# A change to a kernel

A Trainium2 kernel in raw Bass. Each change is traced through the code before it is run; then its result is given, and at the end why.

## The inputs

The reference program's inputs, by name, type and shape:

~~~text
x: float32 [32, 256, 128]
adj: float32 [32, 256, 256]
L0_gnn_w_se: float32 [3, 128]
L0_gnn_b_se: float32 [3]
L0_gnn_conv1_w: float32 [128, 128, 1]
L0_gnn_bn1_g: float32 [128]
L0_gnn_bn1_b: float32 [128]
L0_gnn_bn1_m: float32 [128]
L0_gnn_bn1_v: float32 [128]
L0_gnn_conv2_w: float32 [128, 128, 17]
L0_gnn_bn2_g: float32 [128]
L0_gnn_bn2_b: float32 [128]
L0_gnn_bn2_m: float32 [128]
L0_gnn_bn2_v: float32 [128]
L0_gnn_w_msg: float32 [128, 128]
L0_gnn_b_msg: float32 [128]
L0_gnn_w_ih: float32 [384, 256]
L0_gnn_b_ih: float32 [384]
L0_gnn_w_hh: float32 [384, 128]
L0_gnn_b_hh: float32 [384]
~~~

## The kernel

This version passes the check below. Parts that the changes do not touch are left out, as marked.

~~~python
from contextlib import ExitStack
import numpy as np
import concourse.bass as bass
from concourse import mybir
ALU = mybir.AluOpType
ACT = mybir.ActivationFunctionType
F32 = mybir.dt.float32
F32R = mybir.dt.float32r
P = 128
B = 32
N = 256
TAPS = 17
PAD = 8
EPS = 1e-5
GB = 8
NG = B // GB
C = GB * N
PH = 4
NI = N // PH
J = (N + 2 * PAD) // PH
JP = PAD // PH
CH = 512
NC = C // CH
MB = N // P
NB = CH // P
TG = TAPS // 4
SL = GB * J
QS = SL // NC
STACK = 20
D2, D3, H3, F0, F1, F2, F3, E1, E3 = range(9)
NS = 9
S01, S02, S13, S23, S0123 = range(4, 9)
NSUM = 5
PRODUCTS = [
    (H3, S0123, True), (D2, S02, True), (D3, S13, False),
    (E1, S01, True), (F0, 0, True), (F1, 1, False),
    (E3, S23, False), (F2, 2, False), (F3, 3, False),
]
NP = len(PRODUCTS)
G1, G2, B1, B2, M1, M2, V1, V2, BIR, BIZ, BHR, BHZ, BHN, BIN = range(14)
KAL, KCL, KAR, KCR, KNL, KNR, KNM = range(14, 21)
SEL, IDN = 21, 21 + P
NCST = 21 + 2 * P
ISD1, ISD2, SC1, SC2, SH1, SH2, TM1, TM2, BR, BZ, BH, BSE, BL, BRR, NSC2 = range(15)
NVEC = 15
W1, WMSG, HHR, HHZ, HHN, ICR, ICZ, ICN, IMR, IMZ, IMN = range(11)
NW = 11
NF = 3
SM = 3 + NF * P
ZW = 224
def build(nc, xt_d, xn_d, adj_d, wsm_d, wcv_d, cst_d, bmsg_d, bse_d, selb_d, out_d):
    with ExitStack() as ctx:
        def sb(name, shape, dt=F32):
            return ctx.enter_context(nc.sbuf_tensor(name, shape, dt))
        def sem(name):
            return ctx.enter_context(nc.semaphore(name))
        x = sb("x", [P, C])
        xs = sb("xs", [P, 2, CH])
        x_hi, x_lo = sb("x_hi", [P, C], F32R), sb("x_lo", [P, C], F32R)
        xn = sb("xn", [P, C // P, P])
        adj = sb("adj", [P, 2, 2, MB, N])
        H = sb("H", [P, PH, SL])
        EF = sb("EF", [P, 2, 10, QS])
        V_hi, V_lo = sb("V_hi", [P, NS, SL], F32R), sb("V_lo", [P, NS, SL], F32R)
        cw_hi = sb("cw_hi", [P, TAPS + NSUM * TG, P], F32R)
        cw_lo = sb("cw_lo", [P, TAPS + NSUM * TG, P], F32R)
        w_hl = sb("w_hl", [P, 2, NW, P], F32R)
        w_hi, w_lo = w_hl[:, 0], w_hl[:, 1]
        z_hi, z_lo = sb("z_hi", [P, ZW], F32R), sb("z_lo", [P, ZW], F32R)
        last_tap = sb("last_tap", [P, 1, P])
        cst = sb("cst", [P, NCST])
        vec = sb("vec", [P, NVEC])
        selb = sb("selb", [3, P])
        bse = sb("bse", [3, 1])
        bmsg = sb("bmsg", [2, P])
        bmsg_r = sb("bmsg_r", [2, P], F32R)
        ones_r = sb("ones_r", [2, P], F32R)
        L, R = sb("L", [P, 2, N], F32R), sb("R", [P, 2, N], F32R)
        msg = sb("msg", [P, 2, MB, P])
        m_hi, m_lo = sb("m_hi", [P, C], F32R), sb("m_lo", [P, C], F32R)
        c_hi, c_lo = sb("c_hi", [P, C], F32R), sb("c_lo", [P, C], F32R)
        r, z, hn = sb("r", [P, 2, CH]), sb("z", [P, 2, CH]), sb("hn", [P, 2, CH])
        stats = sb("stats", [P, C // P, 6])
        mv = sb("mv", [P, C // P, 2])
        rstd = sb("rstd", [P, C // P])
        pconst = sb("pconst", [P, 4])
        A = r
        VL, VR = z, hn
        ef = EF[:, :, :, :].rearrange("p u a b -> p (u a b)")
        P1_first = xs
        P1_later = ef[:, 2 * CH:4 * CH].rearrange("p (c n) -> p c n", c=2)
        S_later = [ef[:, (j % 2) * CH:(j % 2 + 1) * CH] for j in range(3)]
        S_first = [x[:, CH:2 * CH], ef[:, SL:SL + CH], ef[:, 0:CH]]
        E_all = ef[:, 0:4 * SL].rearrange("p (c j) -> p c j", c=4)
        F_one = ef[:, 4 * SL:5 * SL]
        w_first = hn[:, 1, 0:SM]
        w_rest = adj[:, 1, :, :, :].rearrange("p b m n -> p (b m n)")[:, 0:(NW - NF) * P]
        taps = xn
        tapsum = [x[:, i * CH:(i + 1) * CH].rearrange("p (g o) -> p g o", g=TG) for i in range(4)]
        tapsum.append(r[:, 0, :].rearrange("p (g o) -> p g o", g=TG))
        x_first = r
        bank = [ctx.enter_context(nc.psum_tensor(f"bank{i}", [P, CH], F32)) for i in range(8)]
        conv1_bank = nmp_bank = [bank[0], bank[1]]
        u_bank, dist_bank, msg_bank = [bank[2], bank[4]], [bank[3], bank[4]], bank[5]
        r_bank, z_bank, in_bank, hn_bank = bank[2], bank[3], bank[4], bank[5]
        conv2_bank = turn_bank = [bank[6], bank[7]]
        x_loaded = [sem(f"x_loaded{k}") for k in range(NC)]
# ... lines 108 to 113 left out
        small_loaded = [sem("small_loaded0"), sem("small_loaded1")]
        pconst_ready, eps_added, pool_step = sem("pconst_ready"), sem("eps_added"), sem("pool_step")
        vec_ready, bse_spread, setup_step = sem("vec_ready"), sem("bse_spread"), sem("setup_step")
        whi_ready, small_ready, gatesw_ready = sem("whi_ready"), sem("small_ready"), sem("gatesw_ready")
        tapsum_ready, cwhi_ready, cw_ready = sem("tapsum_ready"), sem("cwhi_ready"), sem("cw_ready")
        xhi_ready, x_ready = sem("xhi_ready"), sem("x_ready")
        conv1_done, h_ready = sem("conv1_done"), sem("h_ready")
        u_done, sq_ready, usum_done = sem("u_done"), sem("sq_ready"), sem("usum_done")
        lrhi_ready, lr_ready = sem("lrhi_ready"), sem("lr_ready")
        msg_done, msg_half = sem("msg_done"), sem("msg_half")
        msg_summed, msg_ready = sem("msg_summed"), sem("msg_ready")
        dist_done, exp_ready, a_ready = sem("dist_done"), sem("exp_ready"), sem("a_ready")
        nmp_done, mhi_ready, m_ready = sem("nmp_done"), sem("mhi_ready"), sem("m_ready")
        d_ready, vahi_ready, va_ready = sem("d_ready"), sem("vahi_ready"), sem("va_ready")
        e_ready, ef_ready, vbhi_ready, vb_ready = sem("e_ready"), sem("ef_ready"), sem("vbhi_ready"), sem("vb_ready")
        sum23_ready = sem("sum23_ready")
        slot_diff, slot_hi, slot_lo = sem("slot_diff"), sem("slot_hi"), sem("slot_lo")
        conv2_done, s_ready, prod_used = sem("conv2_done"), sem("s_ready"), sem("prod_used")
        t_step, t_ready, chi_ready, c_ready = sem("t_step"), sem("t_ready"), sem("chi_ready"), sem("c_ready")
        gx_done, rhn_done, in_done, z_done = sem("gx_done"), sem("rhn_done"), sem("in_done"), sem("z_done")
        r_ready, hn_ready, z_ready, n_ready = sem("r_ready"), sem("hn_ready"), sem("z_ready"), sem("n_ready")
        gated_ready, narg_ready, diff_ready, f_ready = (
            sem("gated_ready"), sem("narg_ready"), sem("diff_ready"), sem("f_ready"))
        turn_done, y_ready = sem("turn_done"), sem("y_ready")
        stats_ready, mv_ready, rstd_ready, out_ready = (
            sem("stats_ready"), sem("mv_ready"), sem("rstd_ready"), sem("out_ready"))
        block = ctx.enter_context(nc.Block())
        def chunk(t, k):
            return t[:, k * CH:(k + 1) * CH]
        def nodes(t, b, mb):
            return t[:, b * N + mb * P:b * N + (mb + 1) * P]
        def part(t, s, k):
            return t[:, s, k * QS:(k + 1) * QS]
        def phase(t, c):
            return t[:, :].rearrange("p (b c i) -> p c b i", b=GB, c=PH)[:, c]
        def inner(c):
            return H[:, c, :].rearrange("p (b j) -> p b j", b=GB)[:, :, JP:JP + NI]
        def grid(t):
            return t.rearrange("p (b i) -> p b i", b=GB)
        def odd_e(k):
            return EF[:, k % 2, 0:4, :].rearrange("p (a two) j -> p a two j", two=2)[:, :, 1, :]
        def f32(ap):
            return ap.bitcast(F32)
        @block.sync
        def _(sp):
            def load_x(g, k):
                sp.dma_start(chunk(x, k), xt_d[g, :, k * CH:(k + 1) * CH]).then_inc(x_loaded[k], 16)
            def load_xs(g, k):
                sp.dma_start(xs[:, k % 2], xt_d[g, :, k * CH:(k + 1) * CH]).then_inc(xs_loaded[k % 2], 16)
            def load_xn(g, k):
                sp.dma_start(xn[:, NB * k:NB * k + NB, :],
                             xn_d[g, :, NB * k:NB * k + NB, :]).then_inc(xn_loaded[k], 16)
            def load_adj(g, pair):
                sp.dma_start(adj[:, pair % 2], adj_d[g, pair]).then_inc(adj_loaded[pair % 2], 16)
            def store(g, k):
                sp.wait_ge(out_ready, 4 * g + k + 1)
                sp.dma_start(out_d[g, :, NB * k:NB * k + NB, :],
                             xn[:, NB * k:NB * k + NB, :]).then_inc(out_stored[k], 16)
            def adj_rest(g):
                for pair in range(2, 4):
                    sp.wait_ge(a_ready, 8 * g + 2 * pair - 2)
                    load_adj(g, pair)
            sp.dma_start(w_first, wsm_d[:, 0:SM]).then_inc(small_loaded[0], 16)
            load_xs(0, 0)
            sp.dma_start(cst[:, :], cst_d[:, :]).then_inc(cst_loaded, 16)
            load_xs(0, 1)
            sp.dma_start(bse[:, :], bse_d[:, :]).then_inc(bias_loaded, 16)
            sp.dma_start(selb[:, :], selb_d[:, :]).then_inc(bias_loaded, 16)
            sp.dma_start(bmsg[:, :], bmsg_d[:, :]).then_inc(bias_loaded, 16)
            for k in (2, 3):
                sp.dma_start(x_first[:, k - 2], xt_d[0, :, k * CH:(k + 1) * CH]).then_inc(x_first_loaded[k - 2], 16)
            sp.dma_start(taps[:, :, :], wcv_d[:, 0:TAPS - 1, :]).then_inc(taps_loaded, 16)
            sp.dma_start(last_tap[:, :, :], wcv_d[:, TAPS - 1:TAPS, :]).then_inc(taps_loaded, 16)
            load_adj(0, 0)
            sp.dma_start(w_rest, wsm_d[:, SM:]).then_inc(small_loaded[1], 16)
            sp.wait_ge(gatesw_ready, 1)
            load_adj(0, 1)
            sp.wait_ge(sum23_ready, 1)
            for k in range(NC):
                load_x(0, k)
            adj_rest(0)
            sp.wait_ge(cw_ready, NP - 1)
            for k in range(NC):
                load_xn(0, k)
            with sp.Fori(0, NG - 1) as g:
                sp.wait_ge(t_ready, 4)
                for s in range(2):
                    sp.wait_ge(x_ready, 4 * g + s + 3)
                    load_xs(g + 1, s)
                    sp.wait_ge(a_ready, 8 * g + 2 * s + 6)
                    load_adj(g + 1, s)
                for k in range(NC):
                    if k < 2:
                        sp.wait_ge(x_ready, 4 * g + k + 5)
                        load_xs(g + 1, k + 2)
                    sp.wait_ge(diff_ready, 4 * g + k + 1)
                    load_x(g + 1, k)
                adj_rest(g + 1)
                for k in range(NC):
                    store(g, k)
                for k in range(NC):
                    sp.wait_ge(out_stored[k], 16 * g + 16)
                    load_xn(g + 1, k)
            for k in range(NC):
                store(NG - 1, k)
            for k in range(NC):
                sp.wait_ge(out_stored[k], 16 * NG)
        @block.tensor
        def _(pe):
            def mm(out, lhs, rhs, start=False, stop=False):
                return nc.tensor.matmul(out, lhs, rhs, start=start, stop=stop, skip_group_check=True)
            def three(out, w_h, w_l, v_h, v_l, start, stop):
                mm(out, w_h, v_h, start=start)
                mm(out, w_h, v_l)
                return mm(out, w_l, v_h, stop=stop)
            def conv1(g, k):
                pe.wait_ge(x_ready, 4 * g + k + 1)
                if k >= 2:
                    pe.wait_ge(h_ready, 4 * g + k - 1)
                three(conv1_bank[k % 2][:, :], w_hi[:, W1, :], w_lo[:, W1, :], chunk(x_hi, k), chunk(x_lo, k),
                      True, True).then_inc(conv1_done, 1)
            def u_rows(g, q):
                pe.wait_ge(x_ready, 4 * g + 2 * q + 2)
                for i in range(4):
                    b = 4 * q + i
                    s = slice(96 - 32 * i, ZW - 32 * i)
                    last = three(u_bank[q][:, 0:N], z_hi[:, s], z_lo[:, s], x_hi[:, b * N:(b + 1) * N],
                                 x_lo[:, b * N:(b + 1) * N], i == 0, False)
                last.then_inc(u_done, 1)
            def u_squares(g, q):
                pe.wait_ge(sq_ready, 2 * g + q + 1)
                mm(u_bank[q][:, 0:N], cst[:, SEL:SEL + P], VL[:, q, 0:N], stop=True).then_inc(usum_done, 1)
            def messages(g, b):
                if b >= 1:
                    pe.wait_ge(msg_summed, 8 * g + b)
                pe.wait_ge(x_ready, 4 * g + b // 2 + 1)
                rows = bmsg_r[:, :].rearrange("p (o d) -> p o d", o=1).broadcast_to([2, MB, P])
                halves = msg_bank[:, :].rearrange("p (m h d) -> p m h d", m=MB, h=2)
                for mb in range(MB):
                    mm(halves[:, mb], nodes(x_hi, b, mb), w_hl[:, :, WMSG, :], start=(mb == 0))
                    mm(halves[:, mb, 0], nodes(x_lo, b, mb), w_hi[:, WMSG, :])
                mm(halves[:, :, 0], ones_r[:, :], rows, stop=True).then_inc(msg_done, 1)
            def distances(g, b):
                q, i = b // 4, b % 4
                pe.wait_ge(lr_ready, 2 * g + q + 1)
                if b >= 2:
                    pe.wait_ge(exp_ready, 8 * g + b - 1)
                elif b == 1:
                    pe.wait_ge(lrhi_ready, 2 * g + 2)
                rows = slice(32 * i, 32 * i + STACK)
                for mb in range(MB):
                    last = mm(dist_bank[b % 2][:, mb * N:(mb + 1) * N], L[rows, q, mb * P:(mb + 1) * P],
                              R[rows, q, :], start=True, stop=True)
                last.then_inc(dist_done, 1)
            def gather(g, b):
                pair = b // 2
                pe.wait_ge(msg_ready, 8 * g + b + 1)
                pe.wait_ge(a_ready, 8 * g + b + 1)
                if b % 2 == 0:
                    if pair < 2:
                        pe.wait_ge(h_ready, 4 * g + pair + 3)
                    else:
                        pe.wait_ge(m_ready, 4 * g + pair - 1)
                for mb in range(MB):
                    last = mm(nmp_bank[pair % 2][:, (b % 2) * N:(b % 2 + 1) * N], msg[:, b % 2, mb, :],
                              A[:, b % 2, mb * N:(mb + 1) * N], start=(mb == 0), stop=(mb == MB - 1))
                last.then_inc(nmp_done, 1)
            def conv2(g, n, first):
# ... lines 282 to 290 left out
                elif first:
                    pe.wait_ge(cw_ready, n + 1 if n < 6 else n)
                if not first and n < 2:
                    pe.wait_ge(y_ready, 4 * g + n - 1)
# ... lines 295 to 327 left out
            def gates(g, k):
                xk, mk, ck = ((chunk(a, k), chunk(b, k)) for a, b in ((x_hi, x_lo), (m_hi, m_lo), (c_hi, c_lo)))
                def part(out, w, v, start=False, stop=False):
                    return three(out[:, :], w_hi[:, w, :], w_lo[:, w, :], v[0], v[1], start, stop)
                if k >= 1:
# ... lines 333 to 337 left out
                if k >= 1:
                    pe.wait_ge(z_ready, 4 * g + k)
                part(z_bank, HHZ, xk, start=True).then_inc(gx_done, 1)
                if k == 0:
                    pe.wait_ge(m_ready, 4 * g + 4)
                part(r_bank, IMR, mk)
                if k >= 1:
                    part(r_bank, ICR, ck, stop=True).then_inc(rhn_done, 1)
                part(z_bank, IMZ, mk)
                if k >= 1:
                    pe.wait_ge(narg_ready, 4 * g + k)
                part(in_bank, IMN, mk, start=True)
                if k == 0:
                    pe.wait_ge(c_ready, 4 * g + 4)
                    part(r_bank, ICR, ck, stop=True).then_inc(rhn_done, 1)
                part(in_bank, ICN, ck, stop=True).then_inc(in_done, 1)
                part(z_bank, ICZ, ck, stop=True).then_inc(z_done, 1)
            def turn(g, k):
                pe.wait_ge(f_ready, 4 * g + k + 1)
                if k >= 2:
                    pe.wait_ge(y_ready, 4 * g + k - 1)
                for j in range(NB):
                    last = nc.tensor.transpose(turn_bank[k % 2][:, j * P:(j + 1) * P],
                                               r[:, k % 2, j * P:(j + 1) * P], cst[:, IDN:IDN + P])
                last.then_inc(turn_done, 1)
            def gru_stage(g, last):
                for k in range(NC):
                    gates(g, k)
                    if k >= 1:
                        turn(g, k - 1)
                    if not last:
                        conv1(g + 1, k)
                if last:
                    turn(g, NC - 1)
# ... lines 372 to 384 left out
        def _(act):
            def v(c):
                return vec[:, c:c + 1]
            def split_x(g, k, first):
                if first and k >= 2:
                    act.wait_ge(x_first_loaded[k - 2], 16)
                    src = x_first[:, k - 2]
                else:
                    act.wait_ge(xs_loaded[k % 2], 32 * g + 16 * (k // 2) + (16 if first else 0))
                    src = xs[:, k % 2]
                if not first:
                    act.wait_ge(gx_done, 4 * g + k - 3)
                nc.scalar.activation(chunk(x_hi, k), src, ACT.Copy).then_inc(xhi_ready, 1)
            def relu1(g, k):
                act.wait_ge(conv1_done, 4 * g + k + 1)
                src = conv1_bank[k % 2][:, :].rearrange("p (b c i) -> p b c i", b=2, c=PH)
                dst = H[:, :, :].rearrange("p c (b j) -> p b c j", b=GB)[:, 2 * k:2 * k + 2, :, JP:JP + NI]
                nc.scalar.activation(dst, src, ACT.Relu, bias=v(SH1), scale=v(SC1)).then_inc(h_ready, 1)
            def squares(g, q, first):
                act.wait_ge(u_done, 2 * g + q + 1)
                if first:
                    act.wait_ge(small_ready, 3)
                nc.scalar.activation(VL[:, q, 0:N], u_bank[q][:, 0:N], ACT.Square, bias=v(BSE)).then_inc(sq_ready, 1)
            def operands(g, q):
                act.wait_ge(usum_done, 2 * g + q + 1)
                u = u_bank[q][:, 0:N]
                for dst in (VL[:, q, 0:N], L[:, q, :]):
                    nc.scalar.activation(dst, u, ACT.Identity, bias=v(BL), scale=cst[:, KAL:KAL + 1])
                for dst in (VR[:, q, 0:N], R[:, q, :]):
                    last = nc.scalar.activation(dst, u, ACT.Identity, bias=v(BRR), scale=cst[:, KAR:KAR + 1])
                last.then_inc(lrhi_ready, 1)
            def message_half(g, b):
                act.wait_ge(msg_done, 8 * g + b + 1)
                if b >= 2:
                    act.wait_ge(nmp_done, 8 * g + b - 1)
                t = msg_bank[:, :].rearrange("p (m h d) -> p m h d", m=MB, h=2)
                nc.scalar.activation(msg[:, b % 2], t[:, :, 1], ACT.Copy).then_inc(msg_half, 1)
            def message(g, b):
                act.wait_ge(msg_summed, 8 * g + b + 1)
                nc.scalar.activation(msg[:, b % 2], msg[:, b % 2], ACT.Relu).then_inc(msg_ready, 1)
            def weights(g, b):
                act.wait_ge(dist_done, 8 * g + b + 1)
                nc.scalar.activation(A[:, b % 2, :], dist_bank[b % 2][:, :], ACT.Exp).then_inc(exp_ready, 1)
            def sums_hi(g, pair):
                act.wait_ge(nmp_done, 8 * g + 2 * pair + 2)
                nc.scalar.activation(chunk(m_hi, pair), nmp_bank[pair % 2][:, :], ACT.Copy).then_inc(mhi_ready, 1)
            def early_hi(g, k):
                act.wait_ge(h_ready, 4 * g + k + 1)
                nc.scalar.activation(part(V_hi, H3, k), part(H, 3, k), ACT.Copy)
                act.wait_ge(d_ready, 4 * g + k + 1)
                nc.scalar.activation(V_hi[:, D2:D3 + 1, k * QS:(k + 1) * QS], EF[:, k % 2, 8:10, :],
                                     ACT.Copy).then_inc(vahi_ready, 1)
            def slot_high(slot, src, n):
                act.wait_ge(slot_diff, n)
                nc.scalar.activation(V_hi[:, slot, :], src, ACT.Copy).then_inc(slot_hi, 1)
            def late_hi(g, k):
                act.wait_ge(ef_ready, 4 * g + k - 3)
                nc.scalar.activation(V_hi[:, F0:F3 + 1, k * QS:(k + 1) * QS], EF[:, k % 2, 4:8, :], ACT.Copy)
                nc.scalar.activation(V_hi[:, E1:E3 + 1, k * QS:(k + 1) * QS], odd_e(k), ACT.Copy).then_inc(vbhi_ready, 1)
            def shared(g, j, first):
                act.wait_ge(conv2_done, NP * g + 3 * j + 1)
                if j == 2:
                    act.wait_ge(prod_used, 6 * g + 2)
                if first:
                    act.wait_ge(*((cw_ready, 2), (slot_diff, 4), (slot_lo, 6))[j])
                elif j == 0:
                    act.wait_ge(vb_ready, 4 * g - 1)
                nc.scalar.activation((S_first if first else S_later)[j], conv2_bank[(3 * j) % 2][:, :], ACT.Identity,
                                     bias=(v(SH2) if j == 0 else 0.0), scale=v(SC2)).then_inc(s_ready, 1)
            def relu2(g, c):
                act.wait_ge(t_ready, 4 * g + c + 1)
                nc.scalar.activation(phase(c_hi, c), inner(c), ACT.Relu).then_inc(chi_ready, 1)
            def mix_head(g):
                squares(g, 0, False)
                message_half(g, 0)
                act.wait_ge(f_ready, 4 * g)
                squares(g, 1, False)
                operands(g, 0)
                message(g, 0)
                operands(g, 1)
            def mix_stage(g, first):
                for n in range(NP):
                    if n == 0 and first:
                        slot_high(E1, E_all[:, 1], 1)
                        shared(g, 0, first)
# ... lines 470 to 474 left out
                    elif n == 0:
                        late_hi(g, 2)
                        late_hi(g, 3)
                        weights(g, 0)
                        shared(g, 0, first)
                    elif n % 3 == 0 and n < NP:
                        shared(g, n // 3, first)
                    if n in (5, 6, 8):
                        relu2(g, {5: 0, 6: 1, 8: 2}[n])
                    if 1 <= n < GB:
                        message_half(g, n)
                        weights(g, n)
                        message(g, n)
                    if n in (2, 4, 6, 8):
                        sums_hi(g, n // 2 - 1)
                    if first and n == 1:
                        taps_hi()
                        slot_high(F1, F_one, 3)
                    if first and n == 2:
                        slot_high(E3, E_all[:, 3], 3)
                        slot_high(F2, F_one, 4)
                    if first and n == 3:
                        slot_high(F3, F_one, 5)
                relu2(g, 3)
            def gru_stage(g, last):
                for k in range(NC):
                    if not last:
                        split_x(g + 1, k, False)
                    act.wait_ge(rhn_done, 4 * g + k + 1)
                    nc.scalar.activation(r[:, k % 2, :], r_bank[:, :], ACT.Tanh, bias=v(BR), scale=0.5).then_inc(r_ready, 1)
                    nc.scalar.activation(hn[:, k % 2, :], hn_bank[:, :], ACT.Identity, bias=v(BH),
                                         scale=0.5).then_inc(hn_ready, 1)
                    if not last and k in (1, 2):
                        late_hi(g + 1, k - 1)
                    act.wait_ge(z_done, 4 * g + k + 1)
                    nc.scalar.activation(z[:, k % 2, :], z_bank[:, :], ACT.Tanh, bias=v(BZ), scale=0.5).then_inc(z_ready, 1)
                    if not last:
                        relu1(g + 1, k)
                    act.wait_ge(narg_ready, 4 * g + k + 1)
                    nc.scalar.activation(hn[:, k % 2, :], hn[:, k % 2, :], ACT.Tanh,
                                         bias=cst[:, BIN:BIN + 1]).then_inc(n_ready, 1)
                    if not last:
                        early_hi(g + 1, k)
            act.wait_ge(small_loaded[0], 16)
            nc.scalar.activation(w_hi[:, 0:NF, :], w_first[:, 3:SM].rearrange("p (a b) -> p a b", b=P),
                                 ACT.Copy).then_inc(whi_ready, 1)
            for k in range(NC):
                split_x(0, k, True)
            act.wait_ge(vec_ready, 1)
            sums = cw_hi[:, TAPS:, :].rearrange("p (s g) o -> p s g o", g=TG)
            def sum_hi(s):
                nc.scalar.activation(sums[:, s], tapsum[s], ACT.Copy).then_inc(cwhi_ready, 1)
            def taps_hi():
                nc.scalar.activation(cw_hi[:, 0:TAPS - 1, :], taps[:, :, :], ACT.Copy).then_inc(cwhi_ready, 1)
            def gates_hi():
                act.wait_ge(small_loaded[1], 16)
                nc.scalar.activation(w_hi[:, NF:, :], w_rest.rearrange("p (a b) -> p a b", b=P),
                                     ACT.Copy).then_inc(whi_ready, 1)
            relu1(0, 0)
            for k in range(1, NC):
                relu1(0, k)
                early_hi(0, k - 1)
            early_hi(0, NC - 1)
            act.wait_ge(taps_loaded, 32)
            nc.scalar.activation(cw_hi[:, TAPS - 1:TAPS, :], last_tap[:, :, :], ACT.Copy).then_inc(cwhi_ready, 1)
# ... lines 540 to 549 left out
            sum_hi(2)
            mix_stage(0, True)
            with act.Fori(0, NG - 1) as g:
                gru_stage(g, False)
                mix_head(g + 1)
                mix_stage(g + 1, False)
            gru_stage(NG - 1, True)
        @block.gpsimd
        def _(pool):
            def rsqrt(dst, src, eps, n):
                shape = [P, dst.shape[1]]
                nc.gpsimd.tensor_tensor(dst, src, eps.broadcast_to(shape), ALU.add).then_inc(eps_added, 1)
                pool.wait_ge(eps_added, n)
                return nc.gpsimd.tensor_tensor(dst, dst, pconst[:, 2:3].broadcast_to(shape), ALU.pow)
            def pair(t, c):
                return t[:, c:c + 2]
            steps = [0]
            def step(dst, a, b, op):
                nc.gpsimd.tensor_tensor(dst, a, b, op).then_inc(pool_step, 1)
                steps[0] += 1
                pool.wait_ge(pool_step, steps[0])
            for c, value in enumerate((EPS, 4.0 * EPS, -0.5, 0.5)):
                nc.gpsimd.memset(pconst[:, c:c + 1], value).then_inc(pconst_ready, 1)
            pool.wait_ge(pconst_ready, 4)
            pool.wait_ge(cst_loaded, 16)
            rsqrt(pair(vec, ISD1), pair(cst, V1), pconst[:, 0:1], 1).then_inc(eps_added, 1)
            pool.wait_ge(eps_added, 2)
            step(pair(vec, SC1), pair(vec, ISD1), pair(cst, G1), ALU.mult)
            step(pair(vec, TM1), pair(vec, SC1), pair(cst, M1), ALU.mult)
            step(pair(vec, SH1), pair(cst, B1), pair(vec, TM1), ALU.subtract)
            half_c = pconst[:, 3:4]
            step(pair(vec, TM1), pair(cst, BIR), pair(cst, BHR), ALU.add)
            step(pair(vec, BR), pair(vec, TM1), half_c.broadcast_to([P, 2]), ALU.mult)
            nc.gpsimd.tensor_tensor(vec[:, BH:BH + 1], cst[:, BHN:BHN + 1], half_c, ALU.mult).then_inc(vec_ready, 1)
            with pool.Fori(0, NG) as g:
                for k in range(NC):
                    pool.wait_ge(mv_ready, 4 * g + k + 1)
                    rsqrt(rstd[:, NB * k:NB * k + NB], mv[:, NB * k:NB * k + NB, 1], pconst[:, 1:2],
                          4 * g + k + 3).then_inc(rstd_ready, 1)
        @block.vector
        def _(dve):
            steps = [0]
            def step(ins):
                steps[0] += 1
                ins.then_inc(setup_step, 1)
                dve.wait_ge(setup_step, steps[0])
            def v(c):
                return vec[:, c:c + 1]
            def con(c, n=P):
                return cst[0:n, c:c + 1]
            TT, TS, STT = nc.vector.tensor_tensor, nc.vector.tensor_scalar, nc.vector.scalar_tensor_tensor
            def setup_small():
                rows = H[:, :, :].rearrange("p c (b j) -> p (c b) j", b=GB)
                nc.vector.memset(rows[:, :, 0:JP], 0.0)
                nc.vector.memset(rows[:, :, JP + NI:J], 0.0)
                nc.vector.memset(f32(z_hi[:, :]), 0.0)
                nc.vector.memset(f32(ones_r[:, :]), 1.0)
                step(nc.vector.memset(f32(z_lo[:, :]), 0.0))
                dve.wait_ge(whi_ready, 1)
                TT(w_lo[:, 0:NF, :], w_first[:, 3:SM].rearrange("p (a b) -> p a b", b=P), f32(w_hi[:, 0:NF, :]),
                   ALU.subtract).then_inc(small_ready, 1)
            def setup_distance():
                ws = w_first[:, 0:3].rearrange("p (o s) -> p o s", o=1).broadcast_to([P, 4, 3])
                zh, zl = (t[:, 96:116].rearrange("p (q s) -> p q s", q=4)[:, :, 0:3] for t in (z_hi, z_lo))
                nc.vector.tensor_copy(zh, ws)
                dve.wait_ge(bias_loaded, 48)
                step(nc.vector.tensor_copy(bmsg_r[:, :], bmsg[:, :]))
                TT(zl, ws, f32(zh), ALU.subtract)
                dve.wait_ge(cst_loaded, 16)
                STT(bmsg_r[:, :], f32(bmsg_r[:, :]), con(KNM, 2), bmsg[:, :], ALU.mult,
                    ALU.add).then_inc(small_ready, 1)
            def setup_bias():
                dve.wait_ge(bse_spread, 1)
                step(nc.vector.tensor_copy(v(BSE), bank[7][:, 0:1]))
                dve.wait_ge(vec_ready, 1)
                STT(v(BL), v(BSE), con(KAL), con(KCL), ALU.mult, ALU.add)
                STT(v(BRR), v(BSE), con(KAR), con(KCR), ALU.mult, ALU.add)
                TS(v(NSC2), v(SC2), -1.0, None, ALU.mult).then_inc(small_ready, 1)
            def setup_sum(i, a, b):
                t = taps[:, :, :].rearrange("p (g k) o -> p g k o", k=4)
                return TT(tapsum[i], t[:, :, a, :], t[:, :, b, :], ALU.add)
            def setup_gates_lo():
                dve.wait_ge(whi_ready, 2)
                TT(w_lo[:, NF:, :], w_rest.rearrange("p (a b) -> p a b", b=P), f32(w_hi[:, NF:, :]),
                   ALU.subtract).then_inc(gatesw_ready, 1)
            lo_sums, hi_sums = (c[:, TAPS:, :].rearrange("p (s g) o -> p s g o", g=TG) for c in (cw_lo, cw_hi))
            def setup_sum_lo(s, n):
                dve.wait_ge(cwhi_ready, n)
                return TT(lo_sums[:, s], tapsum[s], f32(hi_sums[:, s]), ALU.subtract)
            def setup_last_tap_lo(n):
                dve.wait_ge(cwhi_ready, n)
                return TT(cw_lo[:, TAPS - 1:TAPS, :], last_tap[:, :, :], f32(cw_hi[:, TAPS - 1:TAPS, :]),
                          ALU.subtract)
            def setup_taps_lo(f, n):
                dve.wait_ge(cwhi_ready, n)
                dst, src, hi = (t[:, 0:TAPS - 1, :].rearrange("p (g k) o -> p g k o", k=4)[:, :, f]
                                for t in (cw_lo, taps, cw_hi))
                return TT(dst, src, f32(hi), ALU.subtract)
            def split_x(g, k, first):
                dve.wait_ge(xhi_ready, 4 * g + k + 1)
                src = x_first[:, k - 2] if first and k >= 2 else xs[:, k % 2]
                TT(chunk(x_lo, k), src, f32(chunk(x_hi, k)), ALU.subtract).then_inc(x_ready, 1)
            def shifted(a, n, q):
                flat = H[:, :, :].rearrange("p a b -> p (a b)")
                at = a * SL + q * QS + 1
                return flat[:, at:at + n * SL].rearrange("p (a b) -> p a b", a=n)[:, :, 0:QS]
            def early_differences(g, k):
                dve.wait_ge(h_ready, 4 * g + k + 1)
                TT(EF[:, k % 2, 8, :], part(H, 2, k), part(H, 3, k), ALU.subtract)
                TT(EF[:, k % 2, 9, :], part(H, 3, k), shifted(0, 1, k)[:, 0], ALU.subtract).then_inc(d_ready, 1)
            def early_lo(g, k):
                cols = slice(k * QS, (k + 1) * QS)
                dve.wait_ge(vahi_ready, 4 * g + k + 1)
                TT(part(V_lo, H3, k), part(H, 3, k), f32(part(V_hi, H3, k)), ALU.subtract)
                TT(V_lo[:, D2:D3 + 1, cols], EF[:, k % 2, 8:10, :], f32(V_hi[:, D2:D3 + 1, cols]),
                   ALU.subtract).then_inc(va_ready, 1)
            def slots_e_low():
                TT(E_all[:, 0:2], H[:, 0:2, :], H[:, 2:4, :], ALU.subtract)
            def slots_e_high():
                flat = H[:, :, :].rearrange("p a b -> p (a b)")
                TT(E_all[:, 2:4], H[:, 2:4, :], flat[:, 1:2 * SL + 1].rearrange("p (a b) -> p a b", a=2),
                   ALU.subtract).then_inc(slot_diff, 1)
            def slot_f(c, used):
                dve.wait_ge(slot_lo if used else slot_diff, used or 1)
                nxt = E_all[:, c + 1] if c < 3 else ef[:, 1:SL + 1]
                TT(F_one, E_all[:, c], nxt, ALU.subtract).then_inc(slot_diff, 1)
            def slot_low(slot, src, n):
                dve.wait_ge(slot_hi, n)
                TT(V_lo[:, slot, :], src, f32(V_hi[:, slot, :]), ALU.subtract).then_inc(slot_lo, 1)
            def late_differences_e(g, k):
                cols = slice(k * QS, (k + 1) * QS)
                TT(EF[:, k % 2, 0:2, :], H[:, 0:2, cols], H[:, 2:4, cols], ALU.subtract)
                TT(EF[:, k % 2, 2:4, :], H[:, 2:4, cols], shifted(0, 2, k), ALU.subtract).then_inc(e_ready, 1)
            def late_differences_f(g, k):
                dve.wait_ge(e_ready, 4 * g + k - 3)
                first_e = EF[:, k % 2, :, :].rearrange("p a b -> p (a b)")[:, 1:QS + 1]
                TT(EF[:, k % 2, 7, :], EF[:, k % 2, 3, :], first_e, ALU.subtract)
                TT(EF[:, k % 2, 4:7, :], EF[:, k % 2, 0:3, :], EF[:, k % 2, 1:4, :], ALU.subtract).then_inc(ef_ready, 1)
            def late_lo(g, k):
                cols = slice(k * QS, (k + 1) * QS)
                dve.wait_ge(vbhi_ready, 4 * g + k - 3)
                TT(V_lo[:, F0:F3 + 1, cols], EF[:, k % 2, 4:8, :], f32(V_hi[:, F0:F3 + 1, cols]), ALU.subtract)
                TT(V_lo[:, E1:E3 + 1, cols], odd_e(k), f32(V_hi[:, E1:E3 + 1, cols]),
                   ALU.subtract).then_inc(vb_ready, 1)
            def operands(g, q):
                dve.wait_ge(lrhi_ready, 2 * g + q + 1)
                STT(L[:, q, :], f32(L[:, q, :]), con(KNL), VL[:, q, 0:N], ALU.mult, ALU.add)
                STT(R[:, q, :], f32(R[:, q, :]), con(KNR), VR[:, q, 0:N], ALU.mult, ALU.add).then_inc(lr_ready, 1)
            def mask(g, b):
                if b % 2 == 0:
                    dve.wait_ge(adj_loaded[b // 2 % 2], 32 * g + 16 * (b // 4) + 16)
                dve.wait_ge(exp_ready, 8 * g + b + 1)
                TT(A[:, b % 2, :], A[:, b % 2, :], adj[:, b // 2 % 2, b % 2].rearrange("p m n -> p (m n)"),
                   ALU.mult).then_inc(a_ready, 1)
            def message_sum(g, b):
                dve.wait_ge(msg_half, 8 * g + b + 1)
                t = msg_bank[:, :].rearrange("p (m h d) -> p m h d", m=MB, h=2)
                TT(msg[:, b % 2], t[:, :, 0], msg[:, b % 2], ALU.add).then_inc(msg_summed, 1)
            def sums_lo(g, pair):
                dve.wait_ge(mhi_ready, 4 * g + pair + 1)
                TT(chunk(m_lo, pair), nmp_bank[pair % 2][:, :], f32(chunk(m_hi, pair)),
                   ALU.subtract).then_inc(m_ready, 1)
            def product(g, j, side, first):
                n = 3 * j + 1 + side
                dve.wait_ge(s_ready, 3 * g + j + 1)
                dve.wait_ge(conv2_done, NP * g + n + 1)
                if j == 0 and side == 0 and not first:
                    dve.wait_ge(vb_ready, 4 * g)
                P1 = P1_first if first else P1_later
                dst = grid(P1[:, side, :]) if j == 0 else inner(2 * (j - 1) + side)
                STT(dst, grid(conv2_bank[n % 2][:, :]), v(NSC2 if side else SC2), grid((S_first if first else S_later)[j]), ALU.mult,
                    ALU.add).then_inc(prod_used, 1)
            def conv_sum(g, c, first):
                j, side = 1 + c // 2, c % 2
                t, p1 = inner(c), grid((P1_first if first else P1_later)[:, side, :])
                dve.wait_ge(prod_used, 6 * g + 2 * j + side + 1)
                if c < 2:
                    TT(t, p1, t, ALU.add).then_inc(t_step, 1)
                    dve.wait_ge(t_step, 4 * g + 2 * c + 1)
                    TT(t, t, phase(x, c), ALU.add).then_inc(t_ready, 1)
                    TT(p1, p1, phase(x, c + 2), ALU.add).then_inc(t_step, 1)
                else:
                    dve.wait_ge(t_step, 4 * g + 2 * (c - 2) + 2)
                    TT(t, p1, t, ALU.subtract).then_inc(t_ready, 1)
            def conv_lo(g, c):
                dve.wait_ge(chi_ready, 4 * g + c + 1)
                STT(phase(c_lo, c), inner(c), 0.0, f32(phase(c_hi, c)), ALU.max, ALU.subtract).then_inc(c_ready, 1)
            def rows(k):
                return xn[:, NB * k:NB * k + NB, :]
            def residual(g, k):
                dve.wait_ge(turn_done, 4 * g + k + 1)
                dve.wait_ge(xn_loaded[k], 16 * g + 16)
                STT(rows(k), rows(k), 4.0, turn_bank[k % 2][:, :].rearrange("p (a d) -> p a d", a=NB), ALU.mult,
                    ALU.add).then_inc(y_ready, 1)
            def norm_stats(g, k):
                dve.wait_ge(y_ready, 4 * g + k + 1)
                for j in range(NB):
                    last = nc.vector.bn_stats(stats[:, NB * k + j, :], rows(k)[:, j, :])
                last.then_inc(stats_ready, 1)
            def norm_mean(k):
                for j in range(NB * k, NB * k + NB):
                    last = nc.vector.bn_aggr(mv[:, j, :], stats[:, j, :])
                last.then_inc(mv_ready, 1)
            def normalise(g, k):
                dve.wait_ge(rstd_ready, 4 * g + k + 1)
                for j in range(NB):
                    y, n = rows(k)[:, j, :], NB * k + j
                    last = TS(y, y, mv[:, n, 0:1], rstd[:, n:n + 1], ALU.subtract, ALU.mult)
                last.then_inc(out_ready, 1)
            def mix_stage(g, prev):
                def norm(what, *args):
                    if prev is not None:
                        what(*args)
                def stats_done(k):
                    norm(lambda: dve.wait_ge(stats_ready, 4 * prev + k + 1))
                first = prev is None
                def late_differences(k):
                    late_differences_e(g, k)
                    late_differences_f(g, k)
# ... lines 769 to 860 left out
            def gru_stage(g, last):
                for k in range(NC):
                    rk, zk, hk = r[:, k % 2, :], z[:, k % 2, :], hn[:, k % 2, :]
                    if not last and k == 0:
                        split_x(g + 1, 0, False)
                    dve.wait_ge(r_ready, 4 * g + k + 1)
                    dve.wait_ge(hn_ready, 4 * g + k + 1)
                    STT(hk, rk, 1.0, hk, ALU.add, ALU.mult).then_inc(gated_ready, 1)
                    if not last and k in (1, 2):
                        late_lo(g + 1, k - 1)
                    dve.wait_ge(gated_ready, 4 * g + k + 1)
                    dve.wait_ge(in_done, 4 * g + k + 1)
                    TT(hk, hk, in_bank[:, :], ALU.add).then_inc(narg_ready, 1)
                    if k >= 1:
                        residual(g, k - 1)
                    if not last:
                        early_differences(g + 1, k)
                    dve.wait_ge(n_ready, 4 * g + k + 1)
                    TT(rk, chunk(x, k), hk, ALU.subtract).then_inc(diff_ready, 1)
                    if not last and k < 2:
                        late_differences_e(g + 1, k)
                    dve.wait_ge(diff_ready, 4 * g + k + 1)
                    dve.wait_ge(z_ready, 4 * g + k + 1)
                    STT(rk, zk, -1.0, rk, ALU.add, ALU.mult).then_inc(f_ready, 1)
                    if last and k >= 1:
                        norm_stats(g, k - 1)
                        dve.wait_ge(stats_ready, 4 * g + k)
                        if k < NC - 1:
                            norm_mean(k - 1)
                        if k == 2:
                            normalise(g, 0)
                    if not last:
                        if k < 2:
                            late_differences_f(g + 1, k)
                        if k < NC - 1:
                            split_x(g + 1, k + 1, False)
                        early_lo(g + 1, k)
                if last:
                    residual(g, NC - 1)
                    norm_mean(NC - 2)
                    norm_stats(g, NC - 1)
                    dve.wait_ge(stats_ready, 4 * g + NC)
                    norm_mean(NC - 1)
                    for k in range(1, NC):
                        normalise(g, k)
            setup_small()
            split_x(0, 0, True)
            split_x(0, 1, True)
            setup_distance()
            split_x(0, 2, True)
            split_x(0, 3, True)
            early_differences(0, 0)
            setup_bias()
            early_differences(0, 1)
            early_lo(0, 0)
            dve.wait_ge(va_ready, 1)
            early_differences(0, 2)
            early_lo(0, 1)
            dve.wait_ge(taps_loaded, 32)
            setup_sum(0, 0, 1)
            dve.wait_ge(va_ready, 2)
            early_differences(0, 3)
            early_lo(0, 2)
            step(setup_sum(3, 2, 3))
            TT(tapsum[4], tapsum[0], tapsum[3], ALU.add).then_inc(tapsum_ready, 1)
            early_lo(0, 3)
# ... lines 927 to 931 left out
            mix_stage(0, None)
            with dve.Fori(0, NG - 1) as g:
                gru_stage(g, False)
                mix_stage(g + 1, g)
            gru_stage(NG - 1, True)
def constants():
    con = np.zeros((P, 7), np.float32)
# ... lines 939 to 953 left out
    return con, sel, selb, np.eye(P, dtype=np.float32)
def kernel(**inputs):
    import concourse.bacc as bacc
    from concourse.bass_utils import run_bass_kernel_spmd
    a = {k.replace("L0_gnn_", ""): np.asarray(v) for k, v in inputs.items()}
# ... lines 959 to 983 left out
    drams = [nc.dram_tensor(k, v.shape, F32, kind="ExternalInput").ap() for k, v in arrays.items()]
    out = nc.dram_tensor("out_dram", (NG, P, C // P, P), F32, kind="ExternalOutput").ap()
# ... lines 986 to 990 left out
~~~

## The check

Each version is built for the chip and then run in the instruction-level simulator with its race detector on. The run must end, and the outputs must be finite and agree with the reference within bounds. A version can fail by a data race, a semaphore race, a deadlock, NaN or inf, wrong values, a read of memory that it has not written, or a refusal by the build. The simulator fills memory that was never written with NaN and refuses most reads of bytes that still belong to an earlier tile. The race detector takes semaphore waits and drains, with what follows from them, as order. Queue order serves between TensorE's matmuls and transposes, except in the row-tile case below; on another engine it does not order a compute instruction's write after an earlier compute instruction's read, whatever the distance. It also counts as data races, when nothing orders them, two engines on one PSUM bank and 32-partition quadrant, reads included; two matmuls from different row tiles of one tiling mode into one bank and quadrant; and two Pool instructions in which different Q7 cores both read or both write the same 16 partitions, the cores being counted from each operand's start partition. A wait on an engine's compute instruction covers its earlier compute instructions. Most reads of SBUF or PSUM bytes last written under another tensor's name are refused, padding included.

## Change 1, to the kernel above

~~~diff
--- before.py
+++ after.py
@@ -83,7 +83,8 @@
         stats = sb("stats", [P, C // P, 6])
         mv = sb("mv", [P, C // P, 2])
         rstd = sb("rstd", [P, C // P])
-        pconst = sb("pconst", [P, 4])
+        shift = sb("shift", [P, C // P])
+        pconst = sb("pconst", [P, 5])
         A = r
         VL, VR = z, hn
         ef = EF[:, :, :, :].rearrange("p u a b -> p (u a b)")
@@ -134,6 +135,7 @@
         r_ready, hn_ready, z_ready, n_ready = sem("r_ready"), sem("hn_ready"), sem("z_ready"), sem("n_ready")
         gated_ready, narg_ready, diff_ready, f_ready = (
             sem("gated_ready"), sem("narg_ready"), sem("diff_ready"), sem("f_ready"))
+        shift_ready, half_ready, act_out_ready = sem("shift_ready"), sem("half_ready"), sem("act_out_ready")
         turn_done, y_ready = sem("turn_done"), sem("y_ready")
         stats_ready, mv_ready, rstd_ready, out_ready = (
             sem("stats_ready"), sem("mv_ready"), sem("rstd_ready"), sem("out_ready"))
@@ -165,14 +167,16 @@
                              xn_d[g, :, NB * k:NB * k + NB, :]).then_inc(xn_loaded[k], 16)
             def load_adj(g, pair):
                 sp.dma_start(adj[:, pair % 2], adj_d[g, pair]).then_inc(adj_loaded[pair % 2], 16)
-            def store(g, k):
-                sp.wait_ge(out_ready, 4 * g + k + 1)
+            def store(g, k, by_act=False):
+                if by_act:
+                    sp.wait_ge(act_out_ready, k)
+                else:
+                    sp.wait_ge(out_ready, 4 * g + k + 1)
                 sp.dma_start(out_d[g, :, NB * k:NB * k + NB, :],
                              xn[:, NB * k:NB * k + NB, :]).then_inc(out_stored[k], 16)
-            def adj_rest(g):
-                for pair in range(2, 4):
-                    sp.wait_ge(a_ready, 8 * g + 2 * pair - 2)
-                    load_adj(g, pair)
+            def load_adj_late(g, pair):
+                sp.wait_ge(a_ready, 8 * g + 2 * pair - 2)
+                load_adj(g, pair)
             sp.dma_start(w_first, wsm_d[:, 0:SM]).then_inc(small_loaded[0], 16)
             load_xs(0, 0)
             sp.dma_start(cst[:, :], cst_d[:, :]).then_inc(cst_loaded, 16)
@@ -188,10 +192,11 @@
             sp.dma_start(w_rest, wsm_d[:, SM:]).then_inc(small_loaded[1], 16)
             sp.wait_ge(gatesw_ready, 1)
             load_adj(0, 1)
+            load_adj_late(0, 2)
             sp.wait_ge(sum23_ready, 1)
             for k in range(NC):
                 load_x(0, k)
-            adj_rest(0)
+            load_adj_late(0, 3)
             sp.wait_ge(cw_ready, NP - 1)
             for k in range(NC):
                 load_xn(0, k)
@@ -208,14 +213,17 @@
                         load_xs(g + 1, k + 2)
                     sp.wait_ge(diff_ready, 4 * g + k + 1)
                     load_x(g + 1, k)
-                adj_rest(g + 1)
+                for pair in range(2, 4):
+                    load_adj_late(g + 1, pair)
                 for k in range(NC):
                     store(g, k)
                 for k in range(NC):
                     sp.wait_ge(out_stored[k], 16 * g + 16)
                     load_xn(g + 1, k)
             for k in range(NC):
-                store(NG - 1, k)
+                if k == NC - 1:
+                    sp.wait_ge(half_ready, 1)
+                store(NG - 1, k, k >= 1)
             for k in range(NC):
                 sp.wait_ge(out_stored[k], 16 * NG)
         @block.tensor
@@ -496,6 +504,12 @@
                     if first and n == 3:
                         slot_high(F3, F_one, 5)
                 relu2(g, 3)
+            def normalise(k, first_row):
+                act.wait_ge(shift_ready, k)
+                for j in range(NB * k + first_row, NB * k + NB):
+                    last = nc.scalar.activation(xn[:, j, :], xn[:, j, :], ACT.Identity, bias=shift[:, j:j + 1],
+                                                scale=rstd[:, j:j + 1])
+                last.then_inc(act_out_ready, 1)
             def gru_stage(g, last):
                 for k in range(NC):
                     if not last:
@@ -515,6 +529,10 @@
                                          bias=cst[:, BIN:BIN + 1]).then_inc(n_ready, 1)
                     if not last:
                         early_hi(g + 1, k)
+                if last:
+                    normalise(1, 0)
+                    normalise(2, 0)
+                    normalise(3, 2)
             act.wait_ge(small_loaded[0], 16)
             nc.scalar.activation(w_hi[:, 0:NF, :], w_first[:, 3:SM].rearrange("p (a b) -> p a b", b=P),
                                  ACT.Copy).then_inc(whi_ready, 1)
@@ -568,9 +586,9 @@
                 nc.gpsimd.tensor_tensor(dst, a, b, op).then_inc(pool_step, 1)
                 steps[0] += 1
                 pool.wait_ge(pool_step, steps[0])
-            for c, value in enumerate((EPS, 4.0 * EPS, -0.5, 0.5)):
+            for c, value in enumerate((EPS, 4.0 * EPS, -0.5, 0.5, -1.0)):
                 nc.gpsimd.memset(pconst[:, c:c + 1], value).then_inc(pconst_ready, 1)
-            pool.wait_ge(pconst_ready, 4)
+            pool.wait_ge(pconst_ready, 5)
             pool.wait_ge(cst_loaded, 16)
             rsqrt(pair(vec, ISD1), pair(cst, V1), pconst[:, 0:1], 1).then_inc(eps_added, 1)
             pool.wait_ge(eps_added, 2)
@@ -581,11 +599,21 @@
             step(pair(vec, TM1), pair(cst, BIR), pair(cst, BHR), ALU.add)
             step(pair(vec, BR), pair(vec, TM1), half_c.broadcast_to([P, 2]), ALU.mult)
             nc.gpsimd.tensor_tensor(vec[:, BH:BH + 1], cst[:, BHN:BHN + 1], half_c, ALU.mult).then_inc(vec_ready, 1)
-            with pool.Fori(0, NG) as g:
+            def chunk_rstd(g, k):
+                pool.wait_ge(mv_ready, 4 * g + k + 1)
+                rsqrt(rstd[:, NB * k:NB * k + NB], mv[:, NB * k:NB * k + NB, 1], pconst[:, 1:2],
+                      4 * g + k + 3).then_inc(rstd_ready, 1)
+            with pool.Fori(0, NG - 1) as g:
                 for k in range(NC):
-                    pool.wait_ge(mv_ready, 4 * g + k + 1)
-                    rsqrt(rstd[:, NB * k:NB * k + NB], mv[:, NB * k:NB * k + NB, 1], pconst[:, 1:2],
-                          4 * g + k + 3).then_inc(rstd_ready, 1)
+                    chunk_rstd(g, k)
+            for k in range(NC):
+                chunk_rstd(NG - 1, k)
+                if k >= 1:
+                    pool.wait_ge(rstd_ready, 4 * (NG - 1) + k + 1)
+                    part = slice(NB * k, NB * k + NB)
+                    step(shift[:, part], mv[:, part, 0], rstd[:, part], ALU.mult)
+                    nc.gpsimd.tensor_tensor(shift[:, part], shift[:, part], pconst[:, 4:5].broadcast_to([P, NB]),
+                                            ALU.mult).then_inc(shift_ready, 1)
         @block.vector
         def _(dve):
             steps = [0]
@@ -901,8 +929,11 @@
                     norm_stats(g, NC - 1)
                     dve.wait_ge(stats_ready, 4 * g + NC)
                     norm_mean(NC - 1)
-                    for k in range(1, NC):
-                        normalise(g, k)
+                    dve.wait_ge(rstd_ready, 4 * g + NC)
+                    for j in range(NB * (NC - 1), NB * (NC - 1) + 2):
+                        y = xn[:, j, :]
+                        last_one = TS(y, y, mv[:, j, 0:1], rstd[:, j:j + 1], ALU.subtract, ALU.mult)
+                    last_one.then_inc(half_ready, 1)
             setup_small()
             split_x(0, 0, True)
             split_x(0, 1, True)
~~~

### Trace

1. The hunks in order.
 - SBUF gains `shift` [P,16], and `pconst` grows to 5 columns.
 - New semaphores: `shift_ready`, `half_ready`, `act_out_ready`.
 - `store` gets a `by_act` path, and `adj_rest` becomes `load_adj_late(g, pair)`.
 - For g=0, pair 2 is loaded before the `sum23_ready` wait and pair 3 after the x loads.
 - The loop still loads pairs 2 and 3, and the final stores use the new semaphores.
 - ACT gains `normalise(k, first_row)`, called for (1,0), (2,0), (3,2) in the last GRU stage.
 - Pool writes a fifth constant and peels group 3 out of its loop, adding two multiplies for k=1..3.
 - DVE drops `normalise(g, 1..3)` and normalises only rows 12 and 13 of `xn`, then increments `half_ready`.

2. Space, in bytes per partition.
 - x 8192, xs 4096, x_hi/lo 16384, xn 8192, adj 8192, H 8704, EF 10880, V 39168, cw 37888, w_hl 11264: 152960.
 - z_hi/lo 1792, last_tap 512, cst 1108, vec 60, selb 512, bse 4, the three bmsg/ones tensors 1536: 158484.
 - L/R 4096, msg 2048, m 16384, c 16384, r/z/hn 12288, stats 384, mv 128, rstd 64, pconst 16: 210276.
 - The change adds 64+4, giving 210344. The Trainium skill's SBUF page leaves about 208 KiB, so about 2,500 bytes remain and small padding fits. Three more semaphores are few beside the 256 on the core, of which some are reserved.

3. Early adjacency load, memory side. `load_adj_late(0, 2)` waits `a_ready >= 8*0+4-2 = 2`, then writes `adj[:, 0]`. Masks b=0 and b=1 are the readers of pair 0, and each increments `a_ready` on completion, so both reads are over. `w_rest` is in `adj[:, 1]`, another half. `adj_loaded[0]` goes 16 then 32. Mask 0 waits 16 and mask 4 waits 32, and the second load is issued only after mask 0 has passed its wait. Pair 3 waits 4 and writes `adj[:, 1]` after masks 2 and 3. `gatesw_ready` already precedes pair 1 there. No race.

4. Could the earlier wait deadlock? The x loads now stand behind `a_ready >= 2`.
 - Mask 1 needs `exp_ready` 2, which needs `dist_done` 2 and `lr_ready`. None of those reads `x`.
 - The printed user of loaded `x` is `conv_sum`, whose c=0 needs `prod_used` 3, so product j=1 side 0, `s_ready` 2 and `conv2_done` 5.
 - ACT runs `weights(g, 1)` at n=1, before `shared` j=1 at n=3. Its first wait on `t_ready` is `relu2` at n=5, after `message_half(0, 4)` has needed `nmp_done` 3, hence `a_ready` 3.
 - The exponentials for b=1 are thus available well before x is needed. The DVE order of mask 1 against `conv_sum` is in left-out lines of mix_stage, as is the increment of `sum23_ready`. The printed ACT order requires gathers 0 to 2 before `relu2(0)`. A DVE that waited on x before mask 1 is not shown. No printed line closes a cycle.

5. Pool setup. Five memsets each increment `pconst_ready`, and the wait is now 5, so column 4 (-1.0) is written before use. `part = slice(...)` shadows the outer helper only inside Pool's function, which never calls that helper.

6. Pool counts. Setup leaves `eps_added` at 2. The loop runs g=0..2 with k=0..3, waiting 3 to 14. The peeled calls use g=3: 15, 16, 17, 18, one add each. `rstd_ready` reaches 13..16. `step` has run 5 times in setup and the loop has none, so the peeled steps wait 6, 7, 8. All match.

7. Do Pool's new multiplies read fresh data? The pow writes `rstd` chunk k with `rstd_ready` 12+k+1, and Pool waits for exactly that before `step(shift..., mv, rstd, mult)`. `mv` was covered by `mv_ready`. The second multiply reads `shift` after the `pool_step` wait. The Trainium skill's GPSIMD page asks for a wait where another core's partitions are read; here every operand starts at partition 0 and the waits exist anyway. Operands are SBUF fp32, shape [128,4], legal for Pool. The result is -mean*rstd.

8. ACT `normalise`. k=1 waits `shift_ready` 1 and covers rows 4..7, k=2 waits 2 for rows 8..11, k=3 waits 3 for rows 14 and 15. Pool's increments come once per k=1..3, total 3, from one engine. `shift` columns 4..15 are written, and ACT reads only 4..11, 14 and 15. `rstd` was complete before Pool formed `shift`. Identity with per-partition `scale` and `bias` gives x*rstd - mean*rstd, the same value as subtract then multiply.

9. Is ACT's in-place write to `xn` ordered after DVE's reads by `bn_stats`? For chunk 2: at k=3, `norm_stats(g, 2)` and then the wait `stats_ready` 15; later `norm_mean(2)` increments `mv_ready`, Pool waits for it, then comes `shift_ready` 2. For chunk 3: `stats_ready` 16 precedes `norm_mean(3)`. For chunk 1: `stats_ready` 14 precedes `norm_mean(1)`. `norm_stats` itself waits `y_ready`, so the residual write and the DMA load lie behind too. Closed by that chain.

10. DVE tail. `rstd_ready` 16 implies Pool waited `mv_ready` 16, so DVE's own `mv` and Pool's `rstd` are landed. Rows 12 and 13 were read by `bn_stats`, covered by `stats_ready` 16. ACT touches only rows 14 and 15 of that chunk, so the writes are disjoint. `last_one` leaves the `last` parameter alone. The removed waits for `rstd_ready` 14 and 15 guarded only the removed reads.

11. Stores. k=0 waits `out_ready` 13: 12 from groups 0..2 plus `normalise(g, 0)` at k=2. k=1 waits `act_out_ready` 1, k=2 waits 2, k=3 waits `half_ready` 1 and `act_out_ready` 3. Row coverage of chunk 3 is 12, 13 by DVE and 14, 15 by ACT, complete. `out_stored[k]` still reaches 64.

12. Liveness of the tail. ACT waits on Pool only after all its k=3 activations. DVE's tail waits on `turn_done` 16, `xn_loaded[3]`, `y_ready` 16, `stats_ready` and `rstd_ready`, none of which comes from ACT's `normalise`. Pool waits on DVE only. No cycle.

13. Weighing: counts, value and order all close. The riskiest new access is ACT's in-place write of `xn` after DVE statistics, closed by `act.wait_ge(shift_ready, k)` through `mv_ready` and `stats_ready`. The residual doubt is the reordered SP wait against hidden DVE lines. The forecast is a pass.

Verdict before the run: it passes the check (chance of passing: 88 in 100).

### Result

The version passed the check.

## Why change 1 passed

A near version failed with a semaphore race:

~~~text
SemaphoreRace: Activation (I-1636) increments semaphore 191:out_ready from 13 to 14 and is not ordered after SP (I-210)'s wait for it >= 13, which can be met by DVE (I-2388) (incremented it to 13) and also by this update: on hardware the wait may pass after either.
~~~

From that version to this one:

~~~diff
--- before.py
+++ after.py
@@ -136,5 +136,5 @@
         gated_ready, narg_ready, diff_ready, f_ready = (
             sem("gated_ready"), sem("narg_ready"), sem("diff_ready"), sem("f_ready"))
-        shift_ready, half_ready = sem("shift_ready"), sem("half_ready")
+        shift_ready, half_ready, act_out_ready = sem("shift_ready"), sem("half_ready"), sem("act_out_ready")
         turn_done, y_ready = sem("turn_done"), sem("y_ready")
         stats_ready, mv_ready, rstd_ready, out_ready = (
@@ -168,6 +168,9 @@
             def load_adj(g, pair):
                 sp.dma_start(adj[:, pair % 2], adj_d[g, pair]).then_inc(adj_loaded[pair % 2], 16)
-            def store(g, k):
-                sp.wait_ge(out_ready, 4 * g + k + 1)
+            def store(g, k, by_act=False):
+                if by_act:
+                    sp.wait_ge(act_out_ready, k)
+                else:
+                    sp.wait_ge(out_ready, 4 * g + k + 1)
                 sp.dma_start(out_d[g, :, NB * k:NB * k + NB, :],
                              xn[:, NB * k:NB * k + NB, :]).then_inc(out_stored[k], 16)
@@ -221,5 +224,5 @@
                 if k == NC - 1:
                     sp.wait_ge(half_ready, 1)
-                store(NG - 1, k)
+                store(NG - 1, k, k >= 1)
             for k in range(NC):
                 sp.wait_ge(out_stored[k], 16 * NG)
@@ -507,5 +510,5 @@
                     last = nc.scalar.activation(xn[:, j, :], xn[:, j, :], ACT.Identity, bias=shift[:, j:j + 1],
                                                 scale=rstd[:, j:j + 1])
-                last.then_inc(out_ready, 1)
+                last.then_inc(act_out_ready, 1)
             def gru_stage(g, last):
                 for k in range(NC):
@@ -518,6 +521,4 @@
                     if not last and k in (1, 2):
                         late_hi(g + 1, k - 1)
-                    if last and k == 3:
-                        normalise(1, 0)
                     act.wait_ge(z_done, 4 * g + k + 1)
                     nc.scalar.activation(z[:, k % 2, :], z_bank[:, :], ACT.Tanh, bias=v(BZ), scale=0.5).then_inc(z_ready, 1)
@@ -530,4 +531,5 @@
                         early_hi(g + 1, k)
                 if last:
+                    normalise(1, 0)
                     normalise(2, 0)
                     normalise(3, 2)
~~~

The easiest place to break was the last group's stores, where two engines now normalise chunks. The near version put ACT's increment on `out_ready`, which DVE also raises. Its message says SP's wait for >= 13 could be met by DVE's update to 13 and also by ACT's from 13 to 14, with ACT not ordered after that wait. The rule comes from the message and the check's text.

The passing version ends ACT's work with `last.then_inc(act_out_ready, 1)`, and `sp.wait_ge(act_out_ready, k)` guards chunks 1 to 3. ACT alone raises it, in order 1, 2, 3. Chunk 0's wait for 13 counts DVE alone. DVE's rows 12 and 13 have `half_ready`.

The near version also called `normalise(1, 0)` at k == 3, before the wait on `z_done`. DVE issues `norm_mean(1)` before `normalise(g, 0)`, so the Pool chain could release ACT early; an ACT increment landing first would likely let SP store chunk 0 too soon (not run). The later call follows `narg_ready` 16, hence DVE's chunk 0 and its increment to 13, which SP's wait counts; that order alone would also remove this race, and the separate semaphore removes it whatever the place of the call. In-place writes to `xn` follow the statistics through `mv_ready`, Pool and `shift_ready`.

On a chip. No chip run of this version is shown, and a pass in the simulator leaves that open.

The trace in hindsight. Steps 9 and 11 carried the forecast: 9 closed the data order, and 11 counted the stores but never named the mixed-engine semaphore as the danger. False words: step 4, "The printed user of loaded `x` is `conv_sum`"; `TT(rk, chunk(x, k), hk, ALU.subtract)` reads it too. Step 8, "the same value as subtract then multiply"; equal algebraically, but rounded differently. Step 12, "Pool waits on DVE only"; it also waits on its own `eps_added`, `rstd_ready` and `pool_step`. None changes the outcome. Step 4 rested partly on left-out lines of mix_stage; the pass settles that doubt about a deadlock for the simulated run, and the build settles step 2's space.

To carry over. When a second engine takes over part of the work behind a counted semaphore, check for each wait whether the new engine's increment could also meet it and whether that increment is ordered after the wait or after the increments that the wait counted; here a semaphore raised by ACT alone kept the counts unambiguous.
